# A change to a kernel

A Trainium2 kernel in Tile for eight cores. Each change is traced through the code before it is run; then its result is given, and at the end why.

## The inputs

From the reference program:

~~~python
kernel_name = 'mk_metaformer_d1_conv_nhwc128_9d13c5'
~~~

The reference program's inputs, by name, type and shape, before any split over the cores:

~~~text
x: bfloat16 [4, 256, 128, 128]
L0_conv_wq: bfloat16 [256, 256]
L0_conv_wk: bfloat16 [256, 256]
L0_conv_wv: bfloat16 [256, 256]
L0_conv_wo: bfloat16 [256, 256]
L0_conv_rq: bfloat16 [16, 16, 128, 128]
L0_conv_rk: bfloat16 [16, 16, 128, 128]
L0_conv_rv: bfloat16 [16, 16, 128, 128]
L0_conv_Gq: bfloat16 [16, 1, 1, 1]
L0_conv_Gk: bfloat16 [16, 1, 1, 1]
L0_conv_Gv1: bfloat16 [16, 1, 1, 1]
L0_conv_Gv2: bfloat16 [16, 1, 1, 1]
L0_ffn_gate_w: bfloat16 [64, 128]
L0_ffn_gate_b: bfloat16 [64]
L0_ffn_weight1: bfloat16 [64, 129, 512]
L0_ffn_weight2: bfloat16 [64, 513, 128]
~~~

## The kernel

This version passes the check below. Parts that the changes do not touch are left out, as marked.

~~~python
import concourse.bass as bass
from concourse import mybir
from concourse.masks import make_identity
dt = mybir.dt
AF = mybir.ActivationFunctionType
ALU = mybir.AluOpType
AX = mybir.AxisListType
GROUPS = [list(range(8))]
CORES = ("core_a", "core_b", "hbm")
def input_shard_spec():
    return {
        "x": (None, None, CORES, None),
        "L0_conv_rq": (None, CORES, None, None),
        "L0_conv_rk": (None, CORES, None, None),
        "L0_conv_rv": (None, CORES, None, None),
        "L0_conv_Gq": (CORES, None, None, None),
        "L0_conv_Gk": (CORES, None, None, None),
        "L0_ffn_weight1": (CORES, None, None),
        "L0_ffn_weight2": (CORES, None, None),
    }
def kernel(tc, ins, outs):
    nc = tc.nc
    f32, bf16 = dt.float32, dt.bfloat16
    x = ins["x"]
    out = outs[0]
    ACT, DVE, POOL, PE, SP = nc.scalar, nc.vector, nc.gpsimd, nc.tensor, nc.sync
    rcq = [[nc.dram_tensor(f"rcq{u}_{h}", [8, 2, 16, 1024], bf16) for h in range(2)] for u in range(8)]
    rcvv = [nc.dram_tensor(f"rcvv{u}", [8, 128, 384], bf16) for u in range(8)]
    abd = [nc.dram_tensor(f"abd{k}", [4, 8, 32, 512], bf16) for k in range(8)]
    crd = [nc.dram_tensor(f"crd{n}", [8, 128, 20], f32) for n in range(4)]
    ord_ = [nc.dram_tensor(f"ord{n}", [8, 8, 128], f32) for n in range(4)]
    def coll(stream, out_ap, in_ap, rearrange=None, repeat=None, ns=15000, sizes=None):
        with tc.collective(replica_groups=GROUPS, shared_outs=[out_ap], sems=1, stream=stream) as cc:
            (recv,) = cc.sems
            inc = cc.remote_dma_broadcast_einops(out_ap, in_ap, remote_sem=recv, rearrange=rearrange, repeat=repeat, sizes=sizes)
            cc.wait_inc(recv, inc, acquire=[out_ap], expected_ns=ns)
    from contextlib import ExitStack
    top = ExitStack()
    cst = top.enter_context(tc.sbuf_pool(name="cst", bufs=1))
    ident = cst.tile([128, 128], bf16, name="ident")
    make_identity(nc, ident[:])
    ACT.preload_act_table_set("natural_log_exp_and_others")
    main = ExitStack()
    big = main.enter_context(tc.sbuf_pool(name="big", bufs=1))
    wk = main.enter_context(tc.sbuf_pool(name="wk", bufs=1))
    ps = main.enter_context(tc.psum_pool(name="ps", bufs=1))
    def WK(tag, bufs, shape, dtype):
        return wk.tile(shape, dtype, tag=tag, bufs=bufs, name=tag)
    HOT = ("nb", "mx", "rz", "rzb", "m28", "df8", "var8", "rs8", "st8")
    def SM(shape, dtype, name):
        return wk.tile(shape, dtype, tag="sm_" + name, bufs=2 if name in HOT else 1, name=name)
    def MISC(shape, dtype, name):
        return ps.tile(shape, dtype, tag="misc", bufs=2, name=name)
    def ACC(name):
        return ps.tile([128, 512], f32, tag="acc", bufs=2, name=name)
    def XT(u, eng=None):
        n, gb = u // 2, u % 2
        xt = WK("xt", 1, [128, 2, 8, 128], bf16)
        (eng or ACT).dma_start(xt[:], x[n, :, :, :].rearrange("(k p) g j -> p k g j", p=128)[:, :, 8 * gb:8 * gb + 8, :])
        return xt
    xts = {0: XT(0, SP)}
    wT = {}
    for nm in ("wq", "wk", "wv", "wo"):
        raw = WK("xr", 1, [128, 2, 256], bf16)
        SP.dma_start(raw[:], ins["L0_conv_" + nm][:, :].rearrange("(m p) c -> p m c", p=128))
        wt = cst.tile([128, 2, 256], bf16, name=nm + "T")
        for kh in range(2):
# ... lines 68 to 77 left out
    gv1 = cst.tile([128, 16], f32, name="gv1")
    gv1b = cst.tile([128, 16], bf16, name="gv1b")
    SP.dma_start(gv1b[:], ins["L0_conv_Gv1"][:, :, :, :].rearrange("a b c d -> (a b c d)").partition_broadcast(128))
    DVE.tensor_copy(gv1[:], gv1b[:])
    vs = big.tile([128, 8, 8, 48], bf16, name="vs")
    POOL.memset(vs[:, :, :, 16:32], 0.0)
    def ln_a(st, rows, eps):
        m2 = SM([128, rows], f32, f"m2{rows}")
        df = SM([128, rows], f32, f"df{rows}")
        var = SM([128, rows], f32, f"var{rows}")
        rs = SM([128, rows], f32, f"rs{rows}")
# ... lines 89 to 97 left out
    def ln_b(p, neg):
        m2, rs = p
        if neg:
            DVE.scalar_tensor_tensor(m2[:], m2[:], -0.5, rs[:], op0=ALU.mult, op1=ALU.mult)
        else:
            DVE.tensor_scalar(m2[:], m2[:], 0.5, None, op0=ALU.mult)
    def ln_params(st, rows, eps, neg):
        p = ln_a(st, rows, eps)
        ln_b(p, neg)
        return p
    PS = {}
    def pre_stats(u, part):
        v3 = xts[u][:].rearrange("p k g j -> p (k g) j")
        if part == 0:
            PS[u] = dict(st=SM([128, 16, 6], f32, "st16"))
        st = PS[u]["st"]
        for r in range(8 * part, 8 * part + 8):
            DVE.bn_stats(st[:, r, :], v3[:, r, :])
        if part == 1:
            PS[u]["mr"] = ln_params(st, 16, 1e-6, False)
    def pre_apply(u, part):
        v3 = xts[u][:].rearrange("p k g j -> p (k g) j")
        mean, rs = PS[u]["mr"]
        for r in range(8 * part, 8 * part + 8):
            DVE.tensor_scalar(v3[:, r, :], v3[:, r, :], mean[:, r:r + 1], rs[:, r:r + 1], op0=ALU.subtract, op1=ALU.mult)
# ... lines 123 to 136 left out
    def pre_v(u, g2):
        xt = xts[u]
        pv = MISC([128, 2, 256], f32, "pv")
        for gg in range(2):
            for kh in range(2):
                PE.matmul(pv[:, gg, :], xt[:, kh, 2 * g2 + gg, :], wT["wv"][:, kh, :], start=kh == 0, stop=kh == 1)
        for gg in range(2):
            o = vs[:, :, 2 * g2 + gg, :].rearrange("w d (h c) -> w d h c", c=16)[:, :, 0:3:2, :]
            i0 = pv[:, gg, :].rearrange("w (d h c) -> w d h c", d=8, h=2)
            i1 = gv1[:].rearrange("w (d h) -> w d h", h=2).unsqueeze(3).to_broadcast([128, 8, 2, 16])
            DVE.tensor_tensor(o, i0, i1, ALU.mult)
    def pre_send(u):
        coll("v", rcvv[u][:, :, :], vs[:].rearrange("w d g c -> w d (g c)"), rearrange="R P S F -> S R P F")
    def pre_ln(u):
        for part in range(2):
            pre_stats(u, part)
        for part in range(2):
            pre_apply(u, part)
    def pre_all(u):
        pre_ln(u)
        for i in range(8):
            pre_conv(u, i)
        for i in range(4):
            pre_v(u, i)
        pre_send(u)
    pre_all(0)
    xts[1] = XT(1, SP)
    gsc_b = cst.tile([128, 2], bf16, name="gsc_b")
    gsc = cst.tile([128, 2], f32, name="gsc")
# ... lines 166 to 170 left out
    for k in range(2):
        t1 = big.tile([128, 4, 4, 8, 32], bf16, tag=f"T1_{k}", bufs=1, name=f"T1_{k}")
        t2 = big.tile([128, 2, 2, 4, 8, 32], bf16, tag=f"T2_{k}", bufs=1, name=f"T2_{k}")
# ... lines 174 to 176 left out
    Rh = [big.tile([128, 2, 32, 128], bf16, tag=f"R{h}", bufs=1, name=f"R{h}") for h in range(2)]
# ... lines 178 to 192 left out
    gv2b = cst.tile([128, 1], bf16, name="gv2b")
    gv2 = cst.tile([128, 1], f32, name="gv2")
    ACT.dma_start(gv2b[:], ins["L0_conv_Gv2"][:, 0, 0, :].unsqueeze(1).to_broadcast([16, 8, 1]))
    DVE.tensor_copy(gv2[:], gv2b[:])
    rvT = big.tile([128, 128, 48], bf16, name="rvT")
# ... lines 198 to 215 left out
    gwT = cst.tile([128, 64], bf16, name="gwT")
    gwr = cst.tile([64, 128], bf16, name="gwr")
# ... lines 218 to 221 left out
    gbb = cst.tile([128, 1], bf16, name="gbb")
    gb_ = cst.tile([128, 1], f32, name="gb_")
# ... lines 224 to 226 left out
    pm16 = cst.tile([128, 1], f32, name="pm16")
# ... lines 228 to 230 left out
    def load_v(u):
        vt = big.tile([128, 8, 8, 48], bf16, tag="vt", bufs=1, name="vt")
        SP.dma_start(vt[:].rearrange("w s g c -> w s (g c)"), rcvv[u][:, :, :].rearrange("s w f -> w s f"))
        vts[u] = vt
    def loads(k):
        u, h = k // 2, k % 2
        rq = rcq[u][h]
        T1, T2 = Tb[k % 2]
        K1 = big.tile([128, 8, 128], bf16, tag="K1", bufs=2, name="K1")
        K1r = WK("K1r", 1, [128, 4, 8, 32], bf16)
        SP.dma_start(K1r[:].rearrange("p a b c -> p (a b c)"), rq[:, 1, :, :])
        K1s[k] = (K1, K1r)
        for i in range(8):
            SP.dma_start(
                T1[16 * i:16 * i + 16, i % 4, :, :, :].rearrange("p a b c -> p (a b c)"),
                rq[i, 0, :, :])
        rt2 = rq[:, :, :, :].rearrange("i a c f -> (a c) i f")
        for rt in range(2):
            for jin in range(2):
                p0 = 64 * rt + 32 * jin
                for jp in range(2):
                    f0 = (2 * jp + jin) * 256
                    SP.dma_start(
                        T2[p0:p0 + 32, jp, jin, :, :, :].rearrange("p i g j -> p i (g j)"),
                        rt2[:, 4 * rt:4 * rt + 4, f0:f0 + 256],
                    )
    def k1copy(k):
        K1, K1r = K1s[k]
        DVE.tensor_copy(K1[:].rearrange("p g (a b) -> p a g b", a=4), K1r[:])
    nbs = {}
    def scores(k, jgb):
# ... lines 262 to 264 left out
        if jgb == 0:
            Es[k] = big.tile([128, 8, 2, 16, 32], bf16, tag="E", bufs=3, name="E")
            nbs[k] = SM([128, 1], f32, "nb")
        E, nb = Es[k], nbs[k]
        sc = ps.tile([128, 2, 512], f32, tag="sc", bufs=2, name="sc")
# ... lines 270 to 295 left out
    def zsum(k):
        E = Es[k]
        rz = SM([128, 2, 32], f32, "rz")
        rzb = SM([128, 2, 32], bf16, "rzb")
        for rt in range(2):
            pz = ACC("pz")
            for jgb in range(8):
                PE.matmul(pz[:], ident[:], E[:, jgb, rt, :, :].rearrange("w a b -> w (a b)"), start=jgb == 0, stop=jgb == 7)
            DVE.tensor_reduce(rz[:, rt, :], pz[:].rearrange("w (a i) -> w i a", a=16), axis=AX.X, op=ALU.add)
        DVE.reciprocal(rz[:], rz[:])
        DVE.tensor_copy(rzb[:], rz[:])
        rzs[k] = rzb
    def norm(k, rt):
        E = Es[k]
        DVE.tensor_tensor(E[:, :, rt, :, :], E[:, :, rt, :, :],
                          rzs[k][:, rt, :].unsqueeze(1).unsqueeze(1).to_broadcast([128, 8, 16, 32]), ALU.mult)
    def ab_tile(u, q):
        vt = vts[u]
        E2 = (Es[2 * u], Es[2 * u + 1])
        if q == 0:
            ABs[u] = WK("ab", 1, [128, 8, 512], bf16)
        AB = ABs[u]
        if q < 4:
            ic = q
            pa = ACC("pa")
            for h in range(2):
                for il in range(2):
                    i = 2 * ic + il
                    ev = E2[h][:, :, i // 4, :, :].rearrange("w jb (a b) ig -> w a jb b ig", a=4)
                    for g2 in range(2):
                        for t in range(4):
                            g8 = 4 * g2 + t
                            PE.matmul(
                                pa[32 * t:32 * t + 32, il * 256 + g2 * 128: il * 256 + (g2 + 1) * 128].rearrange("p (a b c) -> p a b c", a=4, b=8),
                                vt[:, i, g8, 16 * h:16 * h + 32],
                                ev[:, :, :, :, (i % 4) * 8 + g8],
                                start=h == 0 and il == 0 and g2 == 0, stop=h == 1, skip_group_check=True,
                                tile_position=(0, 32 * t),
                            )
            ABC(AB[:, 2 * ic:2 * ic + 2, 0:256], pa[:].rearrange("p (a b) -> p a b", a=2))
        else:
            jc = q - 4
            pb = ACC("pb")
            for h in range(2):
                for jl in range(8):
                    jg = 8 * jc + jl
                    for jq in range(4):
                        PE.matmul(
                            pb[32 * jq:32 * jq + 32, jl * 64:(jl + 1) * 64].rearrange("p (r i) -> p r i", r=2),
                            rvT[:, 32 * jq + jg, 16 * h:16 * h + 32],
                            E2[h][:, jg // 4, :, 4 * jq + jg % 4, :],
                            start=h == 0 and jl == 0, stop=h == 1, skip_group_check=True,
                            tile_position=(0, 32 * jq),
                        )
            ABC(AB[:, :, 256:512].rearrange("p i (j g) -> p i j g", g=8)[:, :, 8 * jc:8 * jc + 8, :],
                pb[:].rearrange("p (j i g) -> p i j g", j=8, i=8))
        if q == 7:
            coll("ab", abd[u][:, :, :, :], AB[:], rearrange="R (t c) S F -> S t R c F", ns=12000, sizes={"t": 4})
    abc_n = [0]
    def ABC(o, i):
        abc_n[0] += 1
        if abc_n[0] % 2:
            ACT.activation(o, i, AF.Copy)
        else:
            DVE.tensor_copy(o, i)
    trs = {}
    def tx(u, m, gh):
        tr = WK("tr", 2, [128, 8, 4, 128], bf16)
        coll("t", tr[:], P[u][m][:, 4 * gh:4 * gh + 4, :], repeat="R p g j -> S p R g j")
        trs[u, m, gh] = tr
    def put(u, m, gh):
        n, gb = u // 2, u % 2
        ov = out[n, m * 128:(m + 1) * 128, :, :].rearrange("p (r q) j -> p r q j", r=8)[:, :, 8 * gb + 4 * gh:8 * gb + 4 * gh + 4, :]
        SP.dma_start(ov, trs[u, m, gh][:])
    P = {}
    def ldx(u, m):
        n, gb = u // 2, u % 2
        xr = WK("xr", 1, [128, 8, 128], bf16)
        ACT.dma_start(xr[:], x[n, m * 128:(m + 1) * 128, 8 * gb:8 * gb + 8, :])
        P[u][("xr", m)] = xr
    def post_load(u):
        n, gb = u // 2, u % 2
        if gb == 0:
            lgs[n] = big.tile([128, 2048], f32, tag="lg", bufs=1, name="lg")
        P[u] = {}
        ldx(u, 0)
        ABr = WK("ab", 1, [128, 2, 4, 512], bf16)
        for k in range(2):
            ACT.dma_start(ABr[:, k, :, :], abd[u][:, 4 * k:4 * k + 4, :, :].rearrange("t s c f -> (s c) t f"))
        P[u]["ab"] = ABr
    def wo(u, m, gh):
        p = P[u]
        if gh == 0:
            p[m] = WK("tb", 2, [128, 8, 128], bf16)
        xr, ABr, tb = p[("xr", m)], p["ab"], p[m]
        pw = MISC([128, 4, 128], f32, "pw")
        PE.matmul(pw[:].rearrange("p a b -> p (a b)"), ident[:], xr[:, 4 * gh:4 * gh + 4, :].rearrange("p a b -> p (a b)"),
                  start=True, stop=False)
        for k in range(2):
            PE.matmul(pw[:], wT["wo"][:, k, m * 128:(m + 1) * 128], ABr[:, k, :, gh * 128:(gh + 1) * 128], start=False, stop=False)
        for k in range(2):
            PE.matmul(
                pw[:].rearrange("p g (q j) -> p g q j", q=4), wT["wo"][:, k, m * 128:(m + 1) * 128],
                ABr[:, k, :, 256:512].rearrange("p q (j g) -> p g q j", g=8)[:, 4 * gh:4 * gh + 4, :, :],
                start=False, stop=k == 1)
        ACT.activation(tb[:, 4 * gh:4 * gh + 4, :], pw[:], AF.Copy)
        if (m, gh) == (0, 1):
            ldx(u, 1)
    def pstats(u, m):
        st = SM([128, 8, 6], f32, "st8")
        for r in range(8):
            DVE.bn_stats(st[:, r, :], P[u][m][:, r, :])
        P[u][("mr", m)] = ln_a(st, 8, 1e-5)
    def papply(u, m):
        ln_b(P[u][("mr", m)], True)
        nm, rs = P[u][("mr", m)]
        ln = WK("ln", 2, [128, 8, 128], bf16)
        for r in range(8):
            ACT.activation(ln[:, r, :], P[u][m][:, r, :], AF.Identity, scale=rs[:, r:r + 1], bias=nm[:, r:r + 1])
        P[u][("ln", m)] = ln
    def gate(u, m, gq):
        ln = P[u][("ln", m)]
        lT = WK("lT", 2, [128, 512], bf16)
        pt = MISC([128, 4, 128], bf16, "pt")
        for a in range(4):
            PE.transpose(pt[:, a, :], ln[:, 4 * gq + a, :], ident[:])
        DVE.tensor_copy(lT[:], pt[:].rearrange("p a b -> p (a b)"))
        P[u][("lT", m, gq)] = lT
    def gate2(u, m, gq):
        lg = lgs[u // 2]
        lT = P[u][("lT", m, gq)]
        pl = MISC([128, 512], f32, "pl")
        PE.matmul(pl[64 * m:64 * m + 64, :], gwT[:], lT[:], start=True, stop=True, tile_position=(0, 64 * m))
        c0 = (u % 2) * 1024 + gq * 512
        ACT.activation(lg[64 * m:64 * m + 64, c0:c0 + 512], pl[64 * m:64 * m + 64, :], AF.Identity, bias=gb_[64 * m:64 * m + 64, :])
    def cand(n):
        lg = lgs[n]
        meta = SM([128, 20], f32, "meta")
        ix = SM([128, 8], dt.uint32, "ix")
        DVE.max(meta[:, 0:8], lg[:])
        DVE.max_index(ix[:], meta[:, 0:8], lg[:])
        ng = SM([128, 1], f32, "ng")
        DVE.tensor_scalar(ng[:], meta[:, 0:1], -1.0, None, op0=ALU.mult)
        se = SM([128, 2], f32, "se")
        for z in range(2):
            junk = WK("xr", 1, [128, 1024], bf16)
            ACT.activation(junk[:], lg[:, 1024 * z:1024 * z + 1024], AF.Exp, bias=ng[:], accum_out=se[:, z:z + 1])
        DVE.tensor_tensor(meta[:, 16:17], se[:, 0:1], se[:, 1:2], ALU.add)
        lo = SM([128, 8], dt.uint32, "lo")
        hi = SM([128, 8], dt.uint32, "hi")
        DVE.tensor_scalar(lo[:], ix[:], 127, None, op0=ALU.bitwise_and)
        DVE.tensor_scalar(hi[:], ix[:], 7, None, op0=ALU.logical_shift_right)
        lof = SM([128, 8], f32, "lof")
        hif = SM([128, 8], f32, "hif")
        DVE.tensor_copy(lof[:], lo[:])
        DVE.tensor_copy(hif[:], hi[:])
        tmp = SM([128, 8], f32, "tmp")
        DVE.tensor_scalar(tmp[:], pm16[:].to_broadcast([128, 8]), 1024.0, None, op0=ALU.mult)
        DVE.tensor_tensor(tmp[:], tmp[:], hif[:], ALU.add)
        DVE.scalar_tensor_tensor(meta[:, 8:16], lof[:], 128.0, tmp[:], op0=ALU.mult, op1=ALU.add)
        DVE.memset(meta[:, 17:20], 0.0)
        coll("cand", crd[n][:, :, :], meta[:], repeat="R p f -> S R p f", ns=8000)
    io = cst.tile([128, 128], f32, name="io")
    POOL.iota(io[:], [[1, 128]], base=0, channel_multiplier=0, allow_small_or_imprecise_dtypes=True)
    toks = cst.tile([128, 4, 4], f32, name="toks")
    prob = cst.tile([128, 4, 4], f32, name="prob")
    lms = {}
    def cand_load(n):
        lm = W[n]["lm"]
        for hf in range(2):
            SP.dma_start(lm[64 * hf:64 * hf + 64, :, :], crd[n][:, :, :].rearrange("r (m e) f -> e (r m) f", m=2))
    def merge(n):
        lm, Lc, Tk = W[n]["lm"], W[n]["Lc"], W[n]["Tk"]
        DVE.tensor_copy(Lc[:].rearrange("p (a k) -> p a k", k=8), lm[:, :, 0:8])
        for r in range(8):
            DVE.tensor_scalar(Tk[:, 16 * r:16 * r + 16].rearrange("p (a k) -> p a k", k=8), lm[:, 2 * r:2 * r + 2, 8:16],
                              16.0 * r, None, op0=ALU.add)
        v8 = SM([128, 8], f32, "v8")
        pos = SM([128, 8], dt.uint32, "pos")
        posf = SM([128, 8], f32, "posf")
        DVE.max(v8[:], Lc[:])
        DVE.max_index(pos[:], v8[:], Lc[:])
        DVE.tensor_copy(posf[:], pos[:])
        ngm = SM([128, 1], f32, "ngm")
        DVE.tensor_scalar(ngm[:], v8[:, 0:1], -1.0, None, op0=ALU.mult)
        ew = SM([128, 16], f32, "ew")
        ACT.activation(ew[:], lm[:, :, 0], AF.Exp, bias=ngm[:])
        p8 = SM([128, 8], f32, "p8")
        ACT.activation(p8[:], v8[:], AF.Exp, bias=ngm[:])
        tot = SM([128, 1], f32, "tot")
        DVE.scalar_tensor_tensor(ew[:], ew[:], 1.0, lm[:, :, 16], op0=ALU.mult, op1=ALU.mult, accum_out=tot[:])
        DVE.reciprocal(tot[:], tot[:])
        t8 = SM([128, 8], f32, "t8")
        for k in range(8):
            DVE.scalar_tensor_tensor(Lc[:], io[:], posf[:, k:k + 1], Tk[:], op0=ALU.is_equal, op1=ALU.mult, accum_out=t8[:, k:k + 1])
        for hf in range(2):
            q = slice(64 * hf, 64 * hf + 64)
            DVE.tensor_copy(toks[q, n, :], t8[q, hf::2])
            DVE.tensor_scalar(prob[q, n, :], p8[q, hf::2], tot[q, :], None, op0=ALU.mult)
    W = {}
    def ffn_weights():
        i1, i2 = ins["L0_ffn_weight1"], ins["L0_ffn_weight2"]
        w1 = big.tile([128, 8, 512], bf16, tag="T1_0", bufs=1, name="w1")
        w2 = big.tile([128, 8, 4, 128], bf16, tag="T2_0", bufs=1, name="w2")
        w1b = big.tile([1, 8, 640], bf16, tag="R0", bufs=1, name="w1b")
        SP.dma_start(w1[:], i1[:, 0:128, :].rearrange("e d h -> d e h"))
        for e in range(8):
            SP.dma_start(w2[:, e, :, :], i2[e, 0:512, :].rearrange("(c p) o -> p c o", p=128))
        SP.dma_start(w1b[:, :, 0:512], i1[:, 128:129, :].rearrange("e d h -> d e h"))
        SP.dma_start(w1b[:, :, 512:640], i2[:, 512:513, :].rearrange("e d o -> d e o"))
        W.update(w1=w1, w2=w2, w1b=w1b)
    ones = cst.tile([1, 1], bf16, name="ones")
    DVE.memset(ones[:], 1.0)
    onec = cst.tile([128, 1], bf16, name="onec")
    DVE.memset(onec[:], 1.0)
    pmask = cst.tile([128, 8], bf16, name="pmask")
    pid = nc.vector.partition_id()
    eall = ident[:, 0:64]
    pm2 = cst.tile([128, 64], bf16, name="pm2")
    DVE.tensor_tensor(pm2[:], ident[:, 0:64], ident[:, 64:128], ALU.add)
    DVE.tensor_copy(pmask[:], pm2[:, bass.ds(pid * 8, 8)])
    F = {}
    def fbuf(n):
        return big.tile([128, 4096], bf16, tag="T1_1" if n % 2 == 0 else "T2_1", bufs=1, name=f"fb{n}")
    def consts():
        c = big.tile([128, 8192], bf16, tag="R1", bufs=1, name="fc")
        for n in range(4):
            o = 384 + 1664 * n
            W[n] = dict(
                lm=c[:, o:o + 640].bitcast(f32).rearrange("p (a b) -> p a b", b=20),
                Lc=c[:, o + 640:o + 896].bitcast(f32), Tk=c[:, o + 896:o + 1152].bitcast(f32),
                osb=c[:, o + 1152:o + 1408].bitcast(f32), o8=c[0:8, o + 1408:o + 1664].bitcast(f32))
        idf = c[:, 0:256].bitcast(f32)
        make_identity(nc, idf)
        tri = c[:, 256:384]
        POOL.memset(tri, 1.0)
        POOL.affine_select(tri, tri, pattern=[[1, 128]], compare_op=ALU.is_gt, fill=0.0, base=0, channel_multiplier=-1)
        W.update(idf=idf, tri=tri)
    def rows_of(n):
        return out[:, :, :, :].rearrange("n o i j -> (n o i) j")
    def f1a(n):
        fb = fbuf(n)
        Tr = fb[:, 0:512].rearrange("p (c d) -> p c d", c=4)
        F[n] = dict(fb=fb, Tr=Tr)
        gii = SM([128, 4], dt.uint32, "gii")
        DVE.tensor_scalar(gii[:], toks[:, n, :], 32768.0 * n, None, op0=ALU.add)
        for c in range(4):
            POOL.indirect_dma_start(out=Tr[:, c, :], out_offset=None, in_=rows_of(n),
                                    in_offset=bass.IndirectOffsetOnAxis(ap=gii[:, c:c + 1], axis=0))
        trow = ACC("trow")
        for c in range(4):
            PE.transpose(trow[:, 128 * c:128 * c + 128], toks[:, n, c:c + 1].to_broadcast([128, 128]), W["idf"])
        eq = fb[:, 512:2560].rearrange("p (c d) -> p c d", c=4)
        for c in range(4):
            DVE.tensor_scalar(eq[:, c, :], trow[:], toks[:, n, c:c + 1], None, op0=ALU.is_equal)
        eqd = fb[:, 2560:3072].rearrange("p (c d) -> p c d", c=4)
        for c in range(4):
            DVE.tensor_tensor(eqd[:, c, :], eq[:, c, 128 * c:128 * c + 128], W["tri"], ALU.mult)
        pcnt = ACC("pcnt")
        for d in range(4):
            for c in range(d + 1):
                PE.matmul(pcnt[:, d:d + 1], eq[:, c, 128 * d:128 * d + 128] if c < d else eqd[:, d, :], onec[:],
                          start=d == 0 and c == 0, stop=c == d, skip_group_check=True)
        si = SM([128, 4], f32, "si")
        sii = SM([128, 4], dt.uint32, f"sii{n}")
        DVE.scalar_tensor_tensor(si[:], pcnt[:, 0:4], 262144.0, toks[:, n, :], op0=ALU.mult, op1=ALU.add)
        DVE.tensor_scalar(sii[:], si[:], 32768.0 * n, None, op0=ALU.add)
        F[n].update(eq=eq, sii=sii)
    def f1b(n):
        fb, Tr = F[n]["fb"], F[n]["Tr"]
        st = SM([128, 4, 6], f32, "st4")
        for c in range(4):
            DVE.bn_stats(st[:, c, :], Tr[:, c, :])
        mean, rs = ln_params(st, 4, 1e-5, False)
        lr = fb[:, 3072:3584].rearrange("p (c d) -> p c d", c=4)
        for c in range(4):
            DVE.tensor_scalar(lr[:, c, :], Tr[:, c, :], mean[:, c:c + 1], rs[:, c:c + 1], op0=ALU.subtract, op1=ALU.mult)
        Pc = SM([128, 4, 8], bf16, "Pc")
        for c in range(4):
            DVE.tensor_scalar(Pc[:, c, :], pmask[:], prob[:, n, c:c + 1], None, op0=ALU.mult)
        pp = ACC("pp")
        for c in range(4):
            PE.matmul(pp[:, 0:8], lr[:, c, :], Pc[:, c, :], start=c == 0, stop=c == 3)
        plT = SM([128, 8], bf16, "plT")
        DVE.tensor_copy(plT[:], pp[:, 0:8])
        w1, w2, w1b = W["w1"], W["w2"], W["w1b"]
        ph = ACC("ph")
        for e in range(8):
            for c in range(4):
                PE.matmul(ph[:, 4 * e + c:4 * e + c + 1], w1[:, e, 128 * c:128 * c + 128], plT[:, e:e + 1],
                          start=e == 0 and c == 0, stop=False, skip_group_check=True)
        for e in range(8):
            for c in range(4):
                PE.matmul(ph[:, 4 * e + c:4 * e + c + 1], w1b[:, e, 128 * c:128 * c + 128], ones[:], start=False, stop=True, skip_group_check=True)
        hT = SM([128, 32], bf16, "hT")
        ACT.activation(hT[:], ph[:, 0:32], AF.Gelu)
        po = ACC("po")
        for e in range(8):
            for c in range(4):
                PE.matmul(po[:, e:e + 1], w2[:, e, c, :], hT[:, 4 * e + c:4 * e + c + 1], start=e == 0 and c == 0, stop=False, skip_group_check=True)
        for e in range(8):
            PE.matmul(po[:, e:e + 1], w1b[:, e, 512:640], ones[:], start=False, stop=True, skip_group_check=True)
        oT = SM([128, 8], f32, "oT")
        DVE.tensor_copy(oT[:], po[:, 0:8])
        pot = ACC("pot")
        PE.transpose(pot[0:8, 0:128], oT[:], W["idf"])
        o8 = W[n]["o8"]
        DVE.tensor_copy(o8[:], pot[0:8, 0:128])
        coll("o", ord_[n][:, :, :], o8[:], repeat="R p f -> S R p f", ns=8000)
    def f2(n):
        fb, Tr, eq, sii = (F[n][x_] for x_ in ("fb", "Tr", "eq", "sii"))
        osb = W[n]["osb"]
        for hf in range(2):
            SP.dma_start(osb[64 * hf:64 * hf + 64, :], ord_[n][:, :, :].rearrange("r e d -> (r e) d"))
        Ws = fb[:, 2560:3072].rearrange("p (c d) -> p c d", c=4)
        for c in range(4):
            DVE.tensor_scalar(Ws[:, c, :], osb[:], prob[:, n, c:c + 1], None, op0=ALU.mult)
        pr = ACC("pr")
        for d in range(4):
            for c in range(4):
                PE.matmul(pr[:, 128 * d:128 * d + 128], eq[:, c, 128 * d:128 * d + 128], Ws[:, c, :], start=c == 0, stop=c == 3)
        orow = fb[:, 3584:4096].rearrange("p (c d) -> p c d", c=4)
        DVE.tensor_tensor(orow, pr[:].rearrange("p (c d) -> p c d", c=4), Tr, ALU.add)
        for d in range(4):
            POOL.indirect_dma_start(
                out=rows_of(n), out_offset=bass.IndirectOffsetOnAxis(ap=sii[:, d:d + 1], axis=0),
                in_=orow[:, d, :], in_offset=None, bounds_check=131071, oob_is_err=False)
    E_ = mybir.EngineType
    with tc.manual_schedule(engines={E_.PE, E_.Activation, E_.DVE, E_.SP, E_.Pool}):
        load_v(0)
# ... lines 626 to 629 left out
        def slot(u, s):
            k = 2 * u + s // 8
            w2, w3 = u + 2, u + 3
            if s in (0, 8) and k > 0:
                zsum(k - 1)
            if u == 0:
                if s in (4, 8):
                    rv_setup(s // 8)
            if s == 0 and u > 1:
                wo(u - 2, 0, 1)
            if s in (1, 2) and k > 0:
                norm(k - 1, s - 1)
            if s in (2, 3) and u > 1:
                wo(u - 2, 1, s - 2)
            if s in (1, 2, 3) and w2 < 8:
                for i in ((0, 1), (2, 3, 4), (5, 6, 7))[s - 1]:
                    pre_conv(w2, i)
            if 4 <= s <= 7 and u > 0:
                ab_tile(u - 1, 2 * s - 8)
                ab_tile(u - 1, 2 * s - 7)
            if u > 1:
                v_ = u - 2
                if s in (1, 4, 9, 12):
                    i = (1, 4, 9, 12).index(s)
                    tx(v_, i // 2, i % 2)
                if s in (4, 9, 12):
                    i = (4, 9, 12).index(s)
# ... lines 657 to 669 left out
                if s == 15:
                    put(v_, 1, 1)
                if s == 15 and u % 2 == 1:
                    cand((u - 3) // 2)
            if w2 < 8 and s in (9, 10):
                pre_v(w2, 2 * s - 18)
                pre_v(w2, 2 * s - 17)
                if s == 10:
                    pre_send(w2)
            if w3 < 8:
                if s == 11:
# ... lines 681 to 686 left out
            if s in (11, 12):
                norm(k - 1, s - 11)
            if s == 12 and u > 0:
                post_load(u - 1)
            if s == 15 and u > 0:
                wo(u - 1, 0, 0)
            if s == 7 and u > 0:
                load_v(u)
        for u in range(8):
            for s in range(16):
                k = 2 * u + s // 8
                if u == 7 and s == 8:
                    ffn_weights()
                scores(k, s % 8)
                slot(u, s)
                if s % 8 == 7 and k + 2 < 16:
                    loads(k + 2)
                    k1copy(k + 2)
        def finish_post(u, first):
            for m, gh in ((0, 0), (0, 1), (1, 0), (1, 1)):
                if (m, gh) != (0, 0) or first:
                    wo(u, m, gh)
                if gh == 1:
                    tx(u, m, 0)
                    tx(u, m, 1)
                    put(u, m, 0)
                    put(u, m, 1)
                    pstats(u, m)
                    papply(u, m)
            for m in range(2):
                for gq in range(2):
                    gate(u, m, gq)
                    gate2(u, m, gq)
        zsum(15)
        norm(15, 0)
        norm(15, 1)
        wo(6, 0, 1)
        wo(6, 1, 0)
        wo(6, 1, 1)
        for q in range(8):
            ab_tile(7, q)
            if q == 1:
                pstats(6, 0)
            if q == 3:
                papply(6, 0)
                pstats(6, 1)
            if q == 5:
                papply(6, 1)
        post_load(7)
        for m in range(2):
            for gq in range(2):
                gate(6, m, gq)
                gate2(6, m, gq)
        for i in range(4):
            tx(6, i // 2, i % 2)
            if i > 0:
                put(6, (i - 1) // 2, (i - 1) % 2)
        put(6, 1, 1)
        consts()
        for n in range(3):
            cand_load(n)
        for n in range(2):
            merge(n)
            f1a(n)
            f1b(n)
        finish_post(7, True)
        cand(3)
        f2(0)
        f2(1)
        merge(2)
        f1a(2)
        f1b(2)
        cand_load(3)
        merge(3)
        f1a(3)
        f1b(3)
        f2(2)
        f2(3)
    main.close()
    top.close()
~~~

## The check

Each version is built for the chip and then run in the instruction-level simulator with its race detector on. The run must end, and the outputs must be finite and agree with the reference within bounds. A version can fail by a data race, a semaphore race, a deadlock, NaN or inf, wrong values, a read of memory that it has not written, or a refusal by the build. The simulator fills memory that was never written with NaN and refuses most reads of bytes that still belong to an earlier tile. Tile gives a tile its slot at its first write; tiles of one tag take their slots in the order in which the code first writes them, while other ready work may be reordered; a deadlock over slots is found when the kernel is built.

## Change 1, to the kernel above

~~~diff
--- before.py
+++ after.py
@@ -28,7 +28,7 @@
     rcvv = [nc.dram_tensor(f"rcvv{u}", [8, 128, 384], bf16) for u in range(8)]
     abd = [nc.dram_tensor(f"abd{k}", [4, 8, 32, 512], bf16) for k in range(8)]
     crd = [nc.dram_tensor(f"crd{n}", [8, 128, 20], f32) for n in range(4)]
-    ord_ = [nc.dram_tensor(f"ord{n}", [8, 8, 128], f32) for n in range(4)]
+    ord_ = {J: nc.dram_tensor(f"ord{J}", [8, 8 * J, 128], f32) for J in (1, 3)}
     def coll(stream, out_ap, in_ap, rearrange=None, repeat=None, ns=15000, sizes=None):
         with tc.collective(replica_groups=GROUPS, shared_outs=[out_ap], sems=1, stream=stream) as cc:
             (recv,) = cc.sems
@@ -368,20 +368,20 @@
         ov = out[n, m * 128:(m + 1) * 128, :, :].rearrange("p (r q) j -> p r q j", r=8)[:, :, 8 * gb + 4 * gh:8 * gb + 4 * gh + 4, :]
         SP.dma_start(ov, trs[u, m, gh][:])
     P = {}
-    def ldx(u, m):
+    def ldx(u, m, eng=ACT):
         n, gb = u // 2, u % 2
         xr = WK("xr", 1, [128, 8, 128], bf16)
-        ACT.dma_start(xr[:], x[n, m * 128:(m + 1) * 128, 8 * gb:8 * gb + 8, :])
+        eng.dma_start(xr[:], x[n, m * 128:(m + 1) * 128, 8 * gb:8 * gb + 8, :])
         P[u][("xr", m)] = xr
-    def post_load(u):
+    def post_load(u, eng=ACT):
         n, gb = u // 2, u % 2
         if gb == 0:
             lgs[n] = big.tile([128, 2048], f32, tag="lg", bufs=1, name="lg")
         P[u] = {}
-        ldx(u, 0)
+        ldx(u, 0, eng)
         ABr = WK("ab", 1, [128, 2, 4, 512], bf16)
         for k in range(2):
-            ACT.dma_start(ABr[:, k, :, :], abd[u][:, 4 * k:4 * k + 4, :, :].rearrange("t s c f -> (s c) t f"))
+            eng.dma_start(ABr[:, k, :, :], abd[u][:, 4 * k:4 * k + 4, :, :].rearrange("t s c f -> (s c) t f"))
         P[u]["ab"] = ABr
     def wo(u, m, gh):
         p = P[u]
@@ -459,40 +459,41 @@
     POOL.iota(io[:], [[1, 128]], base=0, channel_multiplier=0, allow_small_or_imprecise_dtypes=True)
     toks = cst.tile([128, 4, 4], f32, name="toks")
     prob = cst.tile([128, 4, 4], f32, name="prob")
-    lms = {}
+    W, F = {}, {}
     def cand_load(n):
         lm = W[n]["lm"]
         for hf in range(2):
             SP.dma_start(lm[64 * hf:64 * hf + 64, :, :], crd[n][:, :, :].rearrange("r (m e) f -> e (r m) f", m=2))
-    def merge(n):
+    def merge_a(n):
         lm, Lc, Tk = W[n]["lm"], W[n]["Lc"], W[n]["Tk"]
         DVE.tensor_copy(Lc[:].rearrange("p (a k) -> p a k", k=8), lm[:, :, 0:8])
+        v8, pos, posf, ngm = CA(8, f32), CA(8, dt.uint32), CA(8, f32), CA(1, f32)
+        DVE.max(v8, Lc[:])
+        DVE.max_index(pos, v8, Lc[:])
+        DVE.tensor_copy(posf, pos)
+        DVE.tensor_scalar(ngm, v8[:, 0:1], -1.0, None, op0=ALU.mult)
+        ew, p8 = CA(16, f32), CA(8, f32)
+        ACT.activation(ew, lm[:, :, 0], AF.Exp, bias=ngm)
+        ACT.activation(p8, v8, AF.Exp, bias=ngm)
         for r in range(8):
             DVE.tensor_scalar(Tk[:, 16 * r:16 * r + 16].rearrange("p (a k) -> p a k", k=8), lm[:, 2 * r:2 * r + 2, 8:16],
                               16.0 * r, None, op0=ALU.add)
-        v8 = SM([128, 8], f32, "v8")
-        pos = SM([128, 8], dt.uint32, "pos")
-        posf = SM([128, 8], f32, "posf")
-        DVE.max(v8[:], Lc[:])
-        DVE.max_index(pos[:], v8[:], Lc[:])
-        DVE.tensor_copy(posf[:], pos[:])
-        ngm = SM([128, 1], f32, "ngm")
-        DVE.tensor_scalar(ngm[:], v8[:, 0:1], -1.0, None, op0=ALU.mult)
-        ew = SM([128, 16], f32, "ew")
-        ACT.activation(ew[:], lm[:, :, 0], AF.Exp, bias=ngm[:])
-        p8 = SM([128, 8], f32, "p8")
-        ACT.activation(p8[:], v8[:], AF.Exp, bias=ngm[:])
-        tot = SM([128, 1], f32, "tot")
-        DVE.scalar_tensor_tensor(ew[:], ew[:], 1.0, lm[:, :, 16], op0=ALU.mult, op1=ALU.mult, accum_out=tot[:])
-        DVE.reciprocal(tot[:], tot[:])
-        t8 = SM([128, 8], f32, "t8")
+        F[n] = dict(posf=posf, ew=ew, p8=p8)
+    def merge_b(n):
+        lm, Lc, Tk = W[n]["lm"], W[n]["Lc"], W[n]["Tk"]
+        posf, ew, p8 = (F[n][x_] for x_ in ("posf", "ew", "p8"))
+        t8, tot = CA(8, f32), CA(1, f32)
         for k in range(8):
             DVE.scalar_tensor_tensor(Lc[:], io[:], posf[:, k:k + 1], Tk[:], op0=ALU.is_equal, op1=ALU.mult, accum_out=t8[:, k:k + 1])
+        DVE.scalar_tensor_tensor(ew, ew, 1.0, lm[:, :, 16], op0=ALU.mult, op1=ALU.mult, accum_out=tot)
+        DVE.reciprocal(tot, tot)
         for hf in range(2):
             q = slice(64 * hf, 64 * hf + 64)
             DVE.tensor_copy(toks[q, n, :], t8[q, hf::2])
             DVE.tensor_scalar(prob[q, n, :], p8[q, hf::2], tot[q, :], None, op0=ALU.mult)
-    W = {}
+        gii = CA(4, dt.uint32)
+        DVE.tensor_scalar(gii, toks[:, n, :], 32768.0 * n, None, op0=ALU.add)
+        F[n]["gii"] = gii
     def ffn_weights():
         i1, i2 = ins["L0_ffn_weight1"], ins["L0_ffn_weight2"]
         w1 = big.tile([128, 8, 512], bf16, tag="T1_0", bufs=1, name="w1")
@@ -504,45 +505,51 @@
         SP.dma_start(w1b[:, :, 0:512], i1[:, 128:129, :].rearrange("e d h -> d e h"))
         SP.dma_start(w1b[:, :, 512:640], i2[:, 512:513, :].rearrange("e d o -> d e o"))
         W.update(w1=w1, w2=w2, w1b=w1b)
-    ones = cst.tile([1, 1], bf16, name="ones")
+    ones = cst.tile([1, 4], bf16, name="ones")
     DVE.memset(ones[:], 1.0)
     onec = cst.tile([128, 1], bf16, name="onec")
     DVE.memset(onec[:], 1.0)
     pmask = cst.tile([128, 8], bf16, name="pmask")
     pid = nc.vector.partition_id()
-    eall = ident[:, 0:64]
     pm2 = cst.tile([128, 64], bf16, name="pm2")
     DVE.tensor_tensor(pm2[:], ident[:, 0:64], ident[:, 64:128], ALU.add)
     DVE.tensor_copy(pmask[:], pm2[:, bass.ds(pid * 8, 8)])
-    F = {}
     def fbuf(n):
-        return big.tile([128, 4096], bf16, tag="T1_1" if n % 2 == 0 else "T2_1", bufs=1, name=f"fb{n}")
+        if n < 2:
+            return big.tile([128, 4096], bf16, tag="T1_1" if n == 0 else "T2_1", bufs=1, name=f"fb{n}")
+        return big.tile([128, 8192], bf16, tag="E", bufs=3, name=f"fb{n}")
+    def CA(cols, dtype, parts=128):
+        e = cols if dtype == bf16 else 2 * cols
+        o = W["ca"]
+        W["ca"] = o + (e + 1) // 2 * 2
+        v = W["c"][0:parts, o:o + e]
+        return v if dtype == bf16 else v.bitcast(dtype)
     def consts():
         c = big.tile([128, 8192], bf16, tag="R1", bufs=1, name="fc")
+        W.update(c=c, ca=384)
         for n in range(4):
-            o = 384 + 1664 * n
-            W[n] = dict(
-                lm=c[:, o:o + 640].bitcast(f32).rearrange("p (a b) -> p a b", b=20),
-                Lc=c[:, o + 640:o + 896].bitcast(f32), Tk=c[:, o + 896:o + 1152].bitcast(f32),
-                osb=c[:, o + 1152:o + 1408].bitcast(f32), o8=c[0:8, o + 1408:o + 1664].bitcast(f32))
+            W[n] = dict(lm=CA(320, f32).rearrange("p (a b) -> p a b", b=20), Lc=CA(128, f32), Tk=CA(128, f32),
+                        osb=CA(128, f32))
         idf = c[:, 0:256].bitcast(f32)
         make_identity(nc, idf)
         tri = c[:, 256:384]
         POOL.memset(tri, 1.0)
         POOL.affine_select(tri, tri, pattern=[[1, 128]], compare_op=ALU.is_gt, fill=0.0, base=0, channel_multiplier=-1)
         W.update(idf=idf, tri=tri)
-    def rows_of(n):
-        return out[:, :, :, :].rearrange("n o i j -> (n o i) j")
-    def f1a(n):
+    rows = out[:, :, :, :].rearrange("n o i j -> (n o i) j")
+    def SCP(name):
+        return ps.tile([128, 2, 512], f32, tag="sc", bufs=2, name=name)
+    def fb_alloc(n):
         fb = fbuf(n)
-        Tr = fb[:, 0:512].rearrange("p (c d) -> p c d", c=4)
-        F[n] = dict(fb=fb, Tr=Tr)
-        gii = SM([128, 4], dt.uint32, "gii")
-        DVE.tensor_scalar(gii[:], toks[:, n, :], 32768.0 * n, None, op0=ALU.add)
+        F[n].update(fb=fb, Tr=fb[:, 0:512].rearrange("p (c d) -> p c d", c=4))
+    def gat(n):
         for c in range(4):
-            POOL.indirect_dma_start(out=Tr[:, c, :], out_offset=None, in_=rows_of(n),
-                                    in_offset=bass.IndirectOffsetOnAxis(ap=gii[:, c:c + 1], axis=0))
-        trow = ACC("trow")
+            POOL.indirect_dma_start(out=F[n]["Tr"][:, c, :], out_offset=None, in_=rows,
+                                    in_offset=bass.IndirectOffsetOnAxis(ap=F[n]["gii"][:, c:c + 1], axis=0))
+    def eqs(n):
+        fb = F[n]["fb"]
+        tp = SCP("trow")
+        trow = tp[:, 0, :]
         for c in range(4):
             PE.transpose(trow[:, 128 * c:128 * c + 128], toks[:, n, c:c + 1].to_broadcast([128, 128]), W["idf"])
         eq = fb[:, 512:2560].rearrange("p (c d) -> p c d", c=4)
@@ -551,75 +558,87 @@
         eqd = fb[:, 2560:3072].rearrange("p (c d) -> p c d", c=4)
         for c in range(4):
             DVE.tensor_tensor(eqd[:, c, :], eq[:, c, 128 * c:128 * c + 128], W["tri"], ALU.mult)
-        pcnt = ACC("pcnt")
+        pcnt = tp[:, 1, :]
         for d in range(4):
             for c in range(d + 1):
                 PE.matmul(pcnt[:, d:d + 1], eq[:, c, 128 * d:128 * d + 128] if c < d else eqd[:, d, :], onec[:],
                           start=d == 0 and c == 0, stop=c == d, skip_group_check=True)
-        si = SM([128, 4], f32, "si")
-        sii = SM([128, 4], dt.uint32, f"sii{n}")
-        DVE.scalar_tensor_tensor(si[:], pcnt[:, 0:4], 262144.0, toks[:, n, :], op0=ALU.mult, op1=ALU.add)
-        DVE.tensor_scalar(sii[:], si[:], 32768.0 * n, None, op0=ALU.add)
+        si, sii = CA(4, f32), CA(4, dt.uint32)
+        DVE.scalar_tensor_tensor(si, pcnt[:, 0:4], 262144.0, toks[:, n, :], op0=ALU.mult, op1=ALU.add)
+        DVE.tensor_scalar(sii, si, 32768.0 * n, None, op0=ALU.add)
         F[n].update(eq=eq, sii=sii)
-    def f1b(n):
-        fb, Tr = F[n]["fb"], F[n]["Tr"]
-        st = SM([128, 4, 6], f32, "st4")
-        for c in range(4):
-            DVE.bn_stats(st[:, c, :], Tr[:, c, :])
-        mean, rs = ln_params(st, 4, 1e-5, False)
-        lr = fb[:, 3072:3584].rearrange("p (c d) -> p c d", c=4)
-        for c in range(4):
-            DVE.tensor_scalar(lr[:, c, :], Tr[:, c, :], mean[:, c:c + 1], rs[:, c:c + 1], op0=ALU.subtract, op1=ALU.mult)
-        Pc = SM([128, 4, 8], bf16, "Pc")
-        for c in range(4):
-            DVE.tensor_scalar(Pc[:, c, :], pmask[:], prob[:, n, c:c + 1], None, op0=ALU.mult)
-        pp = ACC("pp")
-        for c in range(4):
-            PE.matmul(pp[:, 0:8], lr[:, c, :], Pc[:, c, :], start=c == 0, stop=c == 3)
-        plT = SM([128, 8], bf16, "plT")
-        DVE.tensor_copy(plT[:], pp[:, 0:8])
+    def pool_rows(ns):
+        J = len(ns)
+        st = CA(24 * J, f32).rearrange("p (a b) -> p a b", b=6)
+        for j, n in enumerate(ns):
+            for c in range(4):
+                DVE.bn_stats(st[:, 4 * j + c, :], F[n]["Tr"][:, c, :])
+        mean, rs = ln_params(st, 4 * J, 1e-5, False)
+        pp = SCP("pp")[:, 0, :]
+        for j, n in enumerate(ns):
+            lr = F[n]["fb"][:, 3072:3584].rearrange("p (c d) -> p c d", c=4)
+            Pc = CA(32, bf16).rearrange("p (c e) -> p c e", c=4)
+            for c in range(4):
+                z = 4 * j + c
+                DVE.tensor_scalar(lr[:, c, :], F[n]["Tr"][:, c, :], mean[:, z:z + 1], rs[:, z:z + 1], op0=ALU.subtract, op1=ALU.mult)
+                DVE.tensor_scalar(Pc[:, c, :], pmask[:], prob[:, n, c:c + 1], None, op0=ALU.mult)
+            for c in range(4):
+                PE.matmul(pp[:, 8 * j:8 * j + 8], lr[:, c, :], Pc[:, c, :], start=j == 0 and c == 0, stop=c == 3, skip_group_check=True)
+        plT = CA(8 * J, bf16).rearrange("p (e j) -> p e j", e=8)
+        DVE.tensor_copy(plT, pp[:, 0:8 * J].rearrange("p (j e) -> p e j", e=8))
+        F["pl", J] = plT
+    def experts(ns):
+        J = len(ns)
+        plT = F["pl", J]
         w1, w2, w1b = W["w1"], W["w2"], W["w1b"]
-        ph = ACC("ph")
+        ph = SCP("ph")[:, 0, :]
+        for z in range(32):
+            e, c = z // 4, z % 4
+            PE.matmul(ph[:, J * z:J * z + J], w1[:, e, 128 * c:128 * c + 128], plT[:, e, :], start=z == 0, stop=False, skip_group_check=True)
+        for z in range(32):
+            e, c = z // 4, z % 4
+            PE.matmul(ph[:, J * z:J * z + J], w1b[:, e, 128 * c:128 * c + 128], ones[:, 0:J], start=False, stop=True, skip_group_check=True)
+        hT = CA(32 * J, bf16)
+        ACT.activation(hT, ph[:, 0:32 * J], AF.Gelu)
+        po = SCP("po")
+        for z in range(32):
+            e, c = z // 4, z % 4
+            PE.matmul(po[:, 0, J * e:J * e + J], w2[:, e, c, :], hT[:, J * z:J * z + J], start=z == 0, stop=False, skip_group_check=True)
         for e in range(8):
-            for c in range(4):
-                PE.matmul(ph[:, 4 * e + c:4 * e + c + 1], w1[:, e, 128 * c:128 * c + 128], plT[:, e:e + 1],
-                          start=e == 0 and c == 0, stop=False, skip_group_check=True)
-        for e in range(8):
-            for c in range(4):
-                PE.matmul(ph[:, 4 * e + c:4 * e + c + 1], w1b[:, e, 128 * c:128 * c + 128], ones[:], start=False, stop=True, skip_group_check=True)
-        hT = SM([128, 32], bf16, "hT")
-        ACT.activation(hT[:], ph[:, 0:32], AF.Gelu)
-        po = ACC("po")
-        for e in range(8):
-            for c in range(4):
-                PE.matmul(po[:, e:e + 1], w2[:, e, c, :], hT[:, 4 * e + c:4 * e + c + 1], start=e == 0 and c == 0, stop=False, skip_group_check=True)
-        for e in range(8):
-            PE.matmul(po[:, e:e + 1], w1b[:, e, 512:640], ones[:], start=False, stop=True, skip_group_check=True)
-        oT = SM([128, 8], f32, "oT")
-        DVE.tensor_copy(oT[:], po[:, 0:8])
-        pot = ACC("pot")
-        PE.transpose(pot[0:8, 0:128], oT[:], W["idf"])
-        o8 = W[n]["o8"]
-        DVE.tensor_copy(o8[:], pot[0:8, 0:128])
-        coll("o", ord_[n][:, :, :], o8[:], repeat="R p f -> S R p f", ns=8000)
-    def f2(n):
-        fb, Tr, eq, sii = (F[n][x_] for x_ in ("fb", "Tr", "eq", "sii"))
+            PE.matmul(po[:, 0, J * e:J * e + J], w1b[:, e, 512:640], ones[:, 0:J], start=False, stop=True, skip_group_check=True)
+        oT = CA(8 * J, f32)
+        DVE.tensor_copy(oT.rearrange("p (j e) -> p e j", e=8), po[:, 0, 0:8 * J].rearrange("p (e j) -> p e j", e=8))
+        PE.transpose(po[0:8 * J, 1, 0:128], oT, W["idf"])
+        o8 = CA(128, f32, 8 * J)
+        DVE.tensor_copy(o8, po[0:8 * J, 1, 0:128])
+        F["o8", J] = o8
+    def send_o(J):
+        o8 = F["o8", J]
+        coll("o", ord_[J][:, :, :], o8, repeat="R p f -> S R p f", ns=8000)
+    def new_rows(n, j, J):
+        fb, Tr, eq = (F[n][x_] for x_ in ("fb", "Tr", "eq"))
         osb = W[n]["osb"]
         for hf in range(2):
-            SP.dma_start(osb[64 * hf:64 * hf + 64, :], ord_[n][:, :, :].rearrange("r e d -> (r e) d"))
+            for r in range(8):
+                p0 = 64 * hf + 8 * r
+                SP.dma_start(osb[p0:p0 + 8, :], ord_[J][r, 8 * j:8 * j + 8, :]) if J > 1 else None
+            if J == 1:
+                SP.dma_start(osb[64 * hf:64 * hf + 64, :], ord_[J][:, :, :].rearrange("r e d -> (r e) d"))
         Ws = fb[:, 2560:3072].rearrange("p (c d) -> p c d", c=4)
         for c in range(4):
             DVE.tensor_scalar(Ws[:, c, :], osb[:], prob[:, n, c:c + 1], None, op0=ALU.mult)
-        pr = ACC("pr")
+        pr = SCP("pr")[:, 0, :]
         for d in range(4):
             for c in range(4):
                 PE.matmul(pr[:, 128 * d:128 * d + 128], eq[:, c, 128 * d:128 * d + 128], Ws[:, c, :], start=c == 0, stop=c == 3)
         orow = fb[:, 3584:4096].rearrange("p (c d) -> p c d", c=4)
         DVE.tensor_tensor(orow, pr[:].rearrange("p (c d) -> p c d", c=4), Tr, ALU.add)
+        F[n]["orow"] = orow
+    def scat(n):
         for d in range(4):
             POOL.indirect_dma_start(
-                out=rows_of(n), out_offset=bass.IndirectOffsetOnAxis(ap=sii[:, d:d + 1], axis=0),
-                in_=orow[:, d, :], in_offset=None, bounds_check=131071, oob_is_err=False)
+                out=rows, out_offset=bass.IndirectOffsetOnAxis(ap=F[n]["sii"][:, d:d + 1], axis=0),
+                in_=F[n]["orow"][:, d, :], in_offset=None, bounds_check=131071, oob_is_err=False)
     E_ = mybir.EngineType
     with tc.manual_schedule(engines={E_.PE, E_.Activation, E_.DVE, E_.SP, E_.Pool}):
         load_v(0)
@@ -702,65 +721,100 @@
                 if s % 8 == 7 and k + 2 < 16:
                     loads(k + 2)
                     k1copy(k + 2)
-        def finish_post(u, first):
-            for m, gh in ((0, 0), (0, 1), (1, 0), (1, 1)):
-                if (m, gh) != (0, 0) or first:
-                    wo(u, m, gh)
-                if gh == 1:
-                    tx(u, m, 0)
-                    tx(u, m, 1)
-                    put(u, m, 0)
-                    put(u, m, 1)
-                    pstats(u, m)
-                    papply(u, m)
-            for m in range(2):
-                for gq in range(2):
-                    gate(u, m, gq)
-                    gate2(u, m, gq)
         zsum(15)
         norm(15, 0)
         norm(15, 1)
+        consts()
+        cand_load(0)
+        cand_load(1)
         wo(6, 0, 1)
+        tx(6, 0, 0)
         wo(6, 1, 0)
+        tx(6, 0, 1)
+        put(6, 0, 0)
         wo(6, 1, 1)
+        put(6, 0, 1)
+        pstats(6, 0)
+        merge_a(0)
+        tx(6, 1, 0)
+        cand_load(2)
+        put(6, 1, 0)
         for q in range(8):
             ab_tile(7, q)
+            if q == 0:
+                papply(6, 0)
             if q == 1:
-                pstats(6, 0)
+                merge_b(0)
+            if q == 2:
+                pstats(6, 1)
             if q == 3:
-                papply(6, 0)
-                pstats(6, 1)
+                merge_a(1)
+            if q == 4:
+                papply(6, 1)
             if q == 5:
-                papply(6, 1)
-        post_load(7)
+                merge_b(1)
+            if q == 6:
+                merge_a(2)
+        post_load(7, SP)
+        tx(6, 1, 1)
+        put(6, 1, 1)
         for m in range(2):
             for gq in range(2):
                 gate(6, m, gq)
+        merge_b(2)
+        for m in range(2):
+            for gq in range(2):
                 gate2(6, m, gq)
-        for i in range(4):
-            tx(6, i // 2, i % 2)
-            if i > 0:
-                put(6, (i - 1) // 2, (i - 1) % 2)
-        put(6, 1, 1)
-        consts()
         for n in range(3):
-            cand_load(n)
-        for n in range(2):
-            merge(n)
-            f1a(n)
-            f1b(n)
-        finish_post(7, True)
+            fb_alloc(n)
+        for n in range(3):
+            gat(n)
+        eqs(0)
+        wo(7, 0, 0)
+        wo(7, 0, 1)
+        tx(7, 0, 0)
+        put(7, 0, 0)
+        pstats(7, 0)
+        wo(7, 1, 0)
+        tx(7, 0, 1)
+        put(7, 0, 1)
+        papply(7, 0)
+        wo(7, 1, 1)
+        tx(7, 1, 0)
+        put(7, 1, 0)
+        pstats(7, 1)
+        for gq in range(2):
+            gate(7, 0, gq)
+        papply(7, 1)
+        for gq in range(2):
+            gate2(7, 0, gq)
+        for gq in range(2):
+            gate(7, 1, gq)
+        eqs(1)
+        tx(7, 1, 1)
+        for gq in range(2):
+            gate2(7, 1, gq)
         cand(3)
-        f2(0)
-        f2(1)
-        merge(2)
-        f1a(2)
-        f1b(2)
+        pool_rows((0, 1, 2))
+        eqs(2)
         cand_load(3)
-        merge(3)
-        f1a(3)
-        f1b(3)
-        f2(2)
-        f2(3)
+        put(7, 1, 1)
+        experts((0, 1, 2))
+        send_o(3)
+        merge_a(3)
+        merge_b(3)
+        fb_alloc(3)
+        gat(3)
+        eqs(3)
+        for n in range(3):
+            new_rows(n, n, 3)
+        scat(0)
+        scat(1)
+        pool_rows((3,))
+        experts((3,))
+        send_o(1)
+        scat(2)
+        new_rows(3, 0, 1)
+        scat(3)
     main.close()
     top.close()
~~~

### Trace

1. Hunks in order.
 - `ord_` becomes two DRAM buffers, [8, 8, 128] and [8, 24, 128].
 - `ldx` and `post_load` take an issuing engine (tags `xr`, `ab`).
 - `merge` splits into `merge_a` and `merge_b`. Its small tiles become `CA` slices of tile `c` (tag `R1`).
 - `ones` widens to [1, 4]. `fbuf` places batches 2 and 3 in tag `E`.
 - `f1a`, `f1b` and `f2` split into `fb_alloc`, `gat`, `eqs`, `pool_rows`, `experts`, `send_o`, `new_rows` and `scat`, and `gii` goes to `merge_b`. Their PSUM moves from tag `acc` to tag `sc`.
 - The tail after slot (7, 15) is reordered: `consts` goes earlier, and the `tx`, `put`, `gate`, `gate2` calls are interleaved differently (tags `tr`, `tb`, `ln`, `lT`, `misc`).

2. Does the arena fit 8192 columns?
 - It starts at 384. Each batch takes 640 + 256 + 256 + 256 = 1408, so four reach 6016.
 - `merge_a` takes 16 + 16 + 16 + 2 + 32 + 16 = 98, times 4 = 392. `merge_b` takes 16 + 2 + 8 = 26, times 4 = 104. `eqs` takes 16, times 4 = 64.
 - `pool_rows` takes 144 + 96 + 24 = 264 for J=3 and 48 + 32 + 8 = 88 for J=1.
 - `experts` takes 96 + 48 + 256 = 400, then 32 + 16 + 256 = 304.
 - The end is 7632. `(e + 1) // 2 * 2` keeps every offset even, so each f32 view starts on 4 bytes. It fits.

3. Are the new names bound before their reads? `F[n] = dict(...)` in `merge_a` precedes `F[n]["gii"]` in `merge_b` and `F[n].update` in `fb_alloc`, for n = 0, 1, 2 and later 3. `W["c"]` is set by `consts()`, which now runs before the first `merge_a`. `cand_load` fills all 128 partitions of `lm`, 64 per `hf`. Bound and written.

4. Does the batched expert arithmetic keep its indices?
 - `pp` holds columns 8j+e, and `plT` reorders them to (e, j).
 - `ph` columns are J*z+j with z up to 31, so 96 for J=3. `po` columns are J*e+j. `oT` goes back to 8j+e, and the transpose gives rows 8j+e.
 - `new_rows` reads `ord_[J][r, 8 * j:8 * j + 8, :]` into partitions 64*hf + 8*r, which is the old (r e) order.
 - In `pp` only j=0, c=0 has `start`. The Trainium skill, on the PSUM page, says that this clears the bits of the whole bank, and that a later matmul onto clear bits overwrites. Columns 8 to 23 thus start fresh. The values hold.

5. PSUM: an `sc` tile is two banks, times 2 bufs, with `misc` 2 and `acc` 2, making eight as before. `trow` and `pcnt` lie in different banks of one tile, and so do `po[:, 0]` and the transpose into `po[:, 1]`. Each new `SCP` tile has its last reader traced before its slot is asked for again. Closed.

6. Tag `E`: the tile has 8*2*16*32 = 8192 elements, the same as the new `fb`. `fb2` follows sixteen E tiles and takes the place of an E whose `ab_tile` is traced earlier. `fb3` comes after `ab_tile(7, 7)` too. No wait on later code.

7. Tag `tr`, two slots: tx(6,0,0) and tx(6,0,1) are followed by both puts before tx(6,1,0). put(6,1,0) is traced before tx(7,0,0), which reuses its slot, and put(6,1,1) before tx(7,0,1). Tag `ab`: AB of u=7 is first written after wo(6,1,1), the last reader of the previous ABr. Tag `xr`: ldx(7,0) follows wo(6,1,1). These three close by program order.

8. Tags `lT` and `misc` in the tail. The new lines are two separate nests: one runs `gate(6, m, gq)` for all four (m, gq), then `merge_b(2)`, then a second nest runs `gate2(6, m, gq)` for all four. The old tail alternated `gate` and `gate2`. The declarations are `WK("lT", 2, [128, 512], bf16)` and `MISC` with `bufs=2`. Can four lT tiles be live with two slots?

9. The run by hand, calling the lT tiles L1 to L4 and the `pt` tiles p1 to p4.
 - Trip 1 (0,0): PE transposes into p1, misc slot 0. `DVE.tensor_copy(lT[:], ...)` writes L1, lT slot 0, and frees p1.
 - Trip 2 (0,1): p2 in misc slot 1, L2 in lT slot 1, p2 freed.
 - Trip 3 (1,0): PE transposes into p3, misc slot 0. The DVE copy must first-write L3, which needs L1 or L2 released. Their only reader is `PE.matmul(pl[64 * m:64 * m + 64, :], gwT[:], lT[:], ...)` in `gate2`. That is traced after all four gates, so the DVE copy waits.
 - Trip 4 (1,1): PE transposes into p4, misc slot 1. Its copy is queued behind L3's on DVE.

10. Could PE go on to the first `gate2` and free L1? That matmul writes `pl = MISC([128, 512], f32, "pl")`, the fifth misc tile of this stretch. Both misc slots hold p3 and p4, and each is released only by its copy into L3 or L4. So pl1 waits for copy 3, copy 3 waits for L1's release, and L1's release waits for the matmul that writes pl1. The cycle is closed.

11. Does another order escape it? Tiles of one tag are first written in code order, so pl1 comes after p1 to p4. With two misc slots, at least three of the four pt tiles must be released first, hence at least three lT copies done. With two lT slots the third copy needs one gate2 finished, and every gate2 writes a pl no earlier than pl1. No reordering of ready work helps, and `merge_b(2)` between the nests touches neither tag. The slots of the partly unseen `slot` body do not matter, since the two-slot count alone suffices.

12. The u=7 gates, for contrast: two gates of m=0, then two gate2 of m=0, then two gates of m=1, then two gate2 of m=1, with `eqs(1)` and a `tx` ahead of that last pair. At most two lT tiles are live there, so that stretch would run.

13. The DRAM side, briefly: `gat` reads the whole of `out`, after the puts of batches 0 to 2. `scat(0)` to `scat(2)` follow `gat(3)` in code and on the same engine. Tile records these accesses, and nothing there is met earlier than step 10.

14. Weighing: the arena, indices, banks and the `tr`, `ab`, `xr` and `E` tags all close. The one fault is the lT/misc slot cycle, certain on every schedule and visible while the kernel is built, ahead of any value comparison. The forecast is a deadlock at the third `gate(6, …)` copy.

Verdict before the run: it deadlocks (chance of passing: 3 in 100).

### Result

The version deadlocked.

~~~text
concourse.bass_interp.DeadlockException: Deadlock detected!
Tile lT_11037 (needed by I-11043, InstTensorCopy from kernel.py::422) is waiting for a slot of tag 'lT' (without tag= or offset=, a tile's tag is its name) of pool 'wk' (bufs=2); all of that tag's slots are held by lT_11023, lT_11030.
Tile pl_11066 (needed by I-11067, InstMatmult from kernel.py::428) is waiting for a slot of tag 'misc' of pool 'ps' (bufs=2); all of that tag's slots are held by pt_11038, pt_11045.
If the tiles on a line above must be live at the same time, raise bufs= for their tag or give some of them another tag.
Core 0, ins I-11050, InstTensorCopy from kernel.py::422 deadlocked waiting for instruction I-11043, InstTensorCopy from kernel.py::422 to start in instruction I-11050
Core 0, ins I-11051, InstTensorScalarPtr from kernel.py::487 deadlocked waiting for instruction I-11050, InstTensorCopy from kernel.py::422 to start in instruction I-11051
Core 0, ins I-11052, InstTensorScalarPtr from kernel.py::487 deadlocked waiting for instruction I-11051, InstTensorScalarPtr from kernel.py::487 to complete in instruction I-11052
Core 0, ins I-11053, InstTensorScalarPtr from kernel.py::487 deadlocked waiting for instruction I-11052, InstTensorScalarPtr from kernel.py::487 to complete in instruction I-11053
C
~~~

## Trying a fix

Steps 8 to 11 found it: at line 422, `lT_11037` waits on `lT_11023` and `lT_11030`; at line 428, `pl_11066` waits on `pt_11038` and `pt_11045`. Each `gate2` pair must precede the next `gate` pair, as for u=7; `merge_b(2)` stays inside. The message is cut after line 487.

~~~diff
--- before.py
+++ after.py
@@ -762,6 +762,6 @@
             for gq in range(2):
                 gate(6, m, gq)
-        merge_b(2)
-        for m in range(2):
+            if m == 0:
+                merge_b(2)
             for gq in range(2):
                 gate2(6, m, gq)
~~~

At most two lT tiles are now live. Both pt tiles are copied before the first pl asks for a slot, and each `gate2` pair frees its lT tiles before the next pair of copies. No tile or byte is added, and `merge_b(2)` still precedes `gat(2)`. The risk is a second fault in the new tail that the build never reached: a tag in left-out lines, the twelve-row `ln_params`, or a value slip. The recount finds none. Chance of passing: 77 in 100.

The patched version passed the check.

The run confirms that pairing the gates per m breaks the slot cycle, and that the rest of the new tail builds and agrees with the reference in the simulator; the patched version was not run on a chip. The patch cures the fault. It gives up only the grouping of all four `gate(6, m, gq)` calls ahead of `gate2`, while `merge_b(2)` stays between the m = 0 gates and their `gate2`. The try's "must" is too strong. With three gates ahead of the first `gate2`, pl1 would be the fourth misc tile and would need only p1 and p2 released, which the first two copies do, so this cycle would not form. Nor need both pt tiles be copied before the first pl asks for a slot: that is the order of the code, and pl1 needs only p1's slot. A third `lT` slot would also break the cycle, since the third copy could then run and release p3; whether SBUF has room for it is not shown.

## Why change 1 failed

The deciding rule is that tiles of one tag are first written in code order and a slot is kept until the last access to its tile, here the last reader. The check states the first half; the message shows the second, with slots still held by tiles whose readers have not run. The slot counts are in the code. In the tail before the change, `gate2` straight after each `gate` freed each `lT` before another piled up.

On a chip. The build stops while the instructions are being ordered, so no program exists and nothing reaches a chip.

The trace in hindsight. Steps 9 to 11 decided the result and hold, and the message places the wait at the third copy, as step 14 forecast. Step 11's three releases are right: four `pt` and one `pl` make five tiles over two slots.

Recounted, the arena of step 2 ends at 7632 of 8192. Of steps 2 to 7 and 13, the failing result says nothing of the values. The patched version keeps all the lines they speak of, the per-row `osb` loads of step 4 included, and it passed; it also keeps the u=7 order of step 12. No deciding step rested on left-out lines.

To carry over. When a change groups producer calls ahead of their consumer calls, count the tiles of each tag live at the turn against `bufs`, and check whether the consumer also first-writes a tile of a tag that the waiting producers hold.
